# A change to a kernel

A Trainium2 kernel in Tile for eight cores. Each change is traced through the code before it is run; then its result is given, and at the end why.

## The inputs

From the reference program:

~~~python
kernel_name = 'mk_conv_seq_d1_conv_nhwc256_r4_6969c6'
~~~

The reference program's inputs, by name, type and shape, before any split over the cores:

~~~text
x: bfloat16 [16, 56, 56, 64]
L0_conv_mask_h: bfloat16 [8, 56, 56]
L0_conv_mask_w: bfloat16 [8, 56, 56]
L0_conv_pos_w: bfloat16 [3, 3, 1, 64]
L0_conv_pos_b: bfloat16 [64]
L0_conv_ln1_g: bfloat16 [64]
L0_conv_ln1_b: bfloat16 [64]
L0_conv_q_w: bfloat16 [64, 64]
L0_conv_q_b: bfloat16 [64]
L0_conv_k_w: bfloat16 [64, 64]
L0_conv_k_b: bfloat16 [64]
L0_conv_v_w: bfloat16 [64, 64]
L0_conv_v_b: bfloat16 [64]
L0_conv_lepe_w: bfloat16 [5, 5, 1, 64]
L0_conv_lepe_b: bfloat16 [64]
L0_conv_out_w: bfloat16 [64, 64]
L0_conv_out_b: bfloat16 [64]
L0_conv_ln2_g: bfloat16 [64]
L0_conv_ln2_b: bfloat16 [64]
L0_conv_fc1_w: bfloat16 [64, 256]
L0_conv_fc1_b: bfloat16 [256]
L0_conv_fc2_w: bfloat16 [256, 64]
L0_conv_fc2_b: bfloat16 [64]
~~~

## The kernel

This version passes the check below.

~~~python
import math
from concourse import mybir, bass
from concourse.bass_isa import ReduceOp
from concourse.libnrt import PhysicalAddress, get_dma_mask_from_physical, logical_to_physical_core_id
from concourse.kernels.custom_comms.operand import DstId, remote_transfer
AF = mybir.ActivationFunctionType
ALU = mybir.AluOpType
AX = mybir.AxisListType
BF = mybir.dt.bfloat16
F32 = mybir.dt.float32
I32 = mybir.dt.int32
H = 56
NH = 8
CH = 8
NCH = 7
TOK = CH * H
EPS = 1e-6
SCALE = 8 ** -0.5
RANKS = 8
LN_SAFE = 43.0
MASK_SAFE = 65.0
SHIFT = 21.0
NEG = -30000.0
def to_rank0(node_id_4, logical):
    phys = lambda lg: logical_to_physical_core_id(lg, node_id_4, trn_type="TRN2")
    me = logical % RANKS
    dst = phys(logical - me)
    masks = [get_dma_mask_from_physical(phys(logical - me + r), dst) for r in range(RANKS)]
    return me, dst, masks[me], sum(bin(m).count("1") for m in masks[1:])
def input_shard_spec():
    return {"x": (("core_a", "core_b", "hbm"), None, None, None)}
def kernel(tc, ins, outs):
    nc = tc.nc
    g = lambda n: ins["L0_conv_" + n][tuple(slice(None) for _ in ins["L0_conv_" + n].shape)]
    out = outs[0]
    mm = nc.tensor.matmul
    V = nc.vector
    S = nc.scalar
    P_ = nc.gpsimd
    E_ = mybir.EngineType
    with (
        tc.sbuf_pool(name="cst", bufs=1) as cst,
        tc.sbuf_pool(name="big", bufs=1) as big,
        tc.sbuf_pool(name="wk", bufs=2) as wk,
        tc.sbuf_pool(name="pp", bufs=4) as ppool,
    ):
        lgcm = tc.psum_pool(name="lg", bufs=2)
        lgp = lgcm.__enter__()
        apcm = tc.psum_pool(name="ap", bufs=4)
        msp = apcm.__enter__()
        mansched = tc.manual_schedule(engines={E_.PE, E_.Activation, E_.DVE})
        mansched.__enter__()
        xt = big.tile([112, 56, 64], BF, name="xt")
        xsrc = ins["x"][:, :, :, :].rearrange("b h w c -> (b h) w c")
        nc.sync.dma_start(out=xt[:, 0:28, :], in_=xsrc[:, 0:28, :])
        nc.sync.dma_start(out=xt[:, 28:56, :], in_=xsrc[:, 28:56, :])
        vrow = {}
        def ld(tile_, base, names, eng):
            r = 0
            for n in names:
                src = g(n)
                if n in ("pos_w", "lepe_w"):
                    src, cnt = src.rearrange("a b o c -> (a b o) c"), (9 if n == "pos_w" else 25)
                elif n == "fc1_b":
                    src, cnt = src.rearrange("(m f) -> m f", m=4), 4
                else:
                    src, cnt = src[None, :], 1
                eng.dma_start(out=tile_[r:r + cnt, 0, :], in_=src)
                vrow[n] = base + r
                r += cnt
        rows0 = cst.tile([10, 2, 64], BF, name="rows0")
        rows1 = cst.tile([5, 2, 64], BF, name="rows1")
        rows2 = cst.tile([34, 2, 64], BF, name="rows2")
        w64 = cst.tile([64, 3, 64], BF, name="w64")
        w64l = cst.tile([64, 5, 64], BF, name="w64l")
        mq = cst.tile([128, 8, 56], BF, name="mq")
        w2s = cst.tile([128, 2, 64], BF, name="w2s")
        ld(rows0, 0, ["pos_w", "pos_b"], S)
        S.preload_act_table_set("natural_log_exp_and_others")
        ld(rows1, 10, ["ln1_g", "ln1_b", "q_b", "k_b", "v_b"], S)
        ident = cst.tile([128, 128], BF, name="ident")
        V.memset(ident[:], 1.0)
        P_.affine_select(out=ident[:], in_=ident[:], compare_op=ALU.is_equal, fill=0.0, base=0,
                         pattern=[[-1, 128]], channel_multiplier=1)
        V.memset(mq[32:64], 0.0)
        V.memset(mq[96:128], 0.0)
        nc.sync.dma_start(out=mq[0:56], in_=g("mask_w").rearrange("n q k -> q n k"))
        nc.sync.dma_start(out=mq[64:120], in_=g("mask_h").rearrange("n q k -> q n k"))
        for i, n in enumerate(["q_w", "k_w", "v_w"]):
            nc.sync.dma_start(out=w64[:, i, :], in_=g(n)[:, :])
        ld(rows2, 15, ["lepe_w", "lepe_b", "out_b", "ln2_g", "ln2_b", "fc1_b", "fc2_b"], nc.sync)
        nc.sync.dma_start(out=w64l[:, 0, :], in_=g("out_w")[:, :])
        nc.sync.dma_start(out=w64l[:, 1:5, :], in_=g("fc1_w").rearrange("c (m f) -> c m f", m=4))
        nc.sync.dma_start(out=w2s[:], in_=g("fc2_w").rearrange("(m f) c -> f m c", m=2))
        hm = cst.tile([128, 4], F32, name="hm")
        P_.memset(hm[:], 1.0)
        for k in range(4):
            hv = hm[32 * k:32 * k + 32, :]
            P_.affine_select(out=hv, in_=hv, compare_op=ALU.is_ge, fill=0.0, base=0,
                             pattern=[[-8, 4]], channel_multiplier=1)
            P_.affine_select(out=hv, in_=hv, compare_op=ALU.is_ge, fill=0.0, base=7,
                             pattern=[[8, 4]], channel_multiplier=-1)
        attcm = tc.sbuf_pool(name="att", bufs=1)
        att = attcm.__enter__()
        kt = att.tile([128, 64, 64], BF, name="kt")
        qe = att.tile([128, 4, 56, 56], BF, name="qe")
        eq = cst.tile([128, 8, 2, 64], BF, name="eq")
        dwl = cst.tile([128, 2, 3, 3, 128], BF, name="dwl")
        obd = cst.tile([128, 128], BF, name="obd")
        wo4 = cst.tile([128, 4, 2, 64], BF, name="wo4")
        f1 = cst.tile([128, 2, 128], BF, name="f1")
        xp = [big.tile([128, 58, 30], BF, name=f"xp{i}") for i in range(2)]
        vp = big.tile([128, 2, 2, 30, 30], BF, name="vp")
        vs = [att.tile([128, CH, 272], BF, name=f"vs{i}") for i in range(NCH)]
        for sl in (vp[:, :, :, 0:1, :], vp[:, :, :, 29:30, :], vp[:, :, :, 1:29, 0:1], vp[:, :, :, 1:29, 29:30]):
            P_.memset(sl, 0.0)
        P_.memset(kt[:, 0:56, 56:64], 0.0)
        P_.memset(kt[:, 56:64, :], 0.0)
        P_.memset(eq[:, :, :, 56:64], 0.0)
        P_.memset(vs[0][:].rearrange("p a b -> p (a b)").bitcast(F32), 0.0)
        P_.memset(dwl[:].rearrange("p a b c d -> p (a b c d)").bitcast(F32), 0.0)
        for t in vs[1:]:
            P_.memset(t[:].rearrange("p a b -> p (a b)").bitcast(F32), 0.0)
        P_.memset(obd[:], 0.0)
        P_.memset(wo4[:], 0.0)
        warm = msp.tile([128, 4, 128], F32, name="warm", tag="ms")
        def warmup(n):
            for k in range(n):
                mm(warm[:, k % 4], lhsT=ident[:], rhs=ident[:], start=True, stop=True)
        vec = cst.tile([128, 49], F32, name="vec")
        vecb = cst.tile([128, 49], BF, name="vecb")
        vc = lambda n, k=0: vec[:, vrow[n] + k:vrow[n] + k + 1]
        vcb = lambda n, k=0: vecb[:, vrow[n] + k:vrow[n] + k + 1]
        def vecprep(tile_, n, base, dup=True):
            if dup:
                V.tensor_copy(tile_[:, 1, :], tile_[:, 0, :])
            pv = msp.tile([128, 48], F32, name="pv", tag="ms")
            mm(pv[:, 0:n], lhsT=tile_[:], rhs=ident[0:n, 0:n], start=True, stop=True)
            V.tensor_copy(vec[:, base:base + n], pv[:, 0:n])
            V.tensor_copy(vecb[:, base:base + n], pv[:, 0:n])
        for t in xp:
            for sl in (t[:, 0:1, :], t[:, 57:58, :], t[:, 1:57, 0:1], t[:, 1:57, 29:30]):
                V.memset(sl, 0.0)
        dwp = cst.tile([128, 2, 2, 3, 64], BF, name="dwp")
        V.memset(dwp[:].rearrange("p a b c d -> p (a b c d)").bitcast(F32), 0.0)
        avg = cst.tile([128, 128], BF, name="avg")
        V.memset(avg[:], 0.0)
        V.memset(avg[0:64, 0:64], 1.0 / 64)
        V.memset(avg[64:128, 64:128], 1.0 / 64)
        od = cst.tile([128, 2, 2, 2, 8], BF, name="od")
        V.memset(od[:], 0.0)
        for n2 in range(2):
            V.memset(od[0:64, n2, 0, n2, :], 1.0)
            V.memset(od[64:128, n2, 1, n2, :], 1.0)
        ones = cst.tile([128, 1], BF, name="ones")
        V.memset(ones[:], 1.0)
        eps_t = cst.tile([128, 1], F32, name="eps_t")
        V.memset(eps_t[:], EPS)
        shift_t = cst.tile([128, 1], F32, name="shift_t")
        V.memset(shift_t[:], -SHIFT)
        qbd = cst.tile([128, 128], BF, name="qbd")
        kbd = cst.tile([128, 128], BF, name="kbd")
        rid = cst.tile([128, 2, 64], BF, name="rid")
        for t in (qbd, kbd, rid):
            V.memset(t[:], 0.0)
        iid = cst.tile([128, 64], BF, name="iid")
        V.tensor_tensor(iid[:], ident[:, 0:64], ident[:, 64:128], ALU.add)
        for p in range(2):
            V.tensor_copy(rid[64 * p:64 * p + 64, p, :], iid[64 * p:64 * p + 64, :])
        cen = cst.tile([128, 128], BF, name="cen")
        V.tensor_tensor(cen[:], ident[:], avg[:], ALU.subtract)
        id2 = cst.tile([64, 2, 64], BF, name="id2")
        V.tensor_copy(id2[:, 0, :], ident[0:64, 0:64])
        V.tensor_copy(id2[:, 1, :], ident[0:64, 0:64])
        identp = cst.tile([128, 4, 2, 16], BF, name="identp")
        V.tensor_copy(identp[:], ident[:].rearrange("p (i j r) -> p j i r", i=2, j=4))
        def diag(eng, dst, a, K, dx, base):
            hs = slice(64 * a, 64 * a + 64)
            src = vecb[hs, base:base + K * K].rearrange("p (y x) -> p y x", y=K)[:, :, dx:dx + 1]
            eng.tensor_tensor(dst, iid[hs].unsqueeze(1).to_broadcast([64, K, 64]),
                              src.to_broadcast([64, K, 64]), ALU.mult)
        def xpose(q):
            ps = msp.tile([128, 4, 2, 56], F32, name="ms", tag="ms")
            for k in range(4):
                w2 = 4 * q + k
                mm(ps[:, k], lhsT=xt[:, 2 * w2:2 * w2 + 2, :], rhs=ident[0:112, 0:112], start=True, stop=True)
            for i in range(2):
                o_ = xp[i][:, 1:57, 1 + 4 * q:5 + 4 * q].rearrange("p h w -> p w h")
                if i == 0 and q < 3:
                    V.tensor_copy(o_, ps[:, :, i, :])
                else:
                    S.copy(o_, ps[:, :, i, :])
        warmup(20)
        for q in range(3):
            xpose(q)
        vecprep(rows0, 10, 0)
        for q in range(3, 7):
            xpose(q)
        for p in range(2):
            for dx in range(3):
                wpos = p + dx - 1
                pair, a = wpos // 2, wpos % 2
                s = pair + 1 if p == 0 else pair
                diag(V, dwp[64 * a:64 * a + 64, p, s], a, 3, dx, vrow["pos_w"])
        wraw = cst.tile([128, 8, 64], BF, name="wraw")
        wgt = cst.tile([128, 7, 64], BF, name="wgt")
        vg = cst.tile([128, 64], BF, name="vg")
        fb = cst.tile([128, 8], F32, name="fb")
        fbv = cst.tile([128, 2], F32, name="fbv")
        def dense1():
            vecprep(rows1, 5, 10)
            pw = msp.tile([128, 192], F32, name="pw", tag="ms")
            mm(pw[:], lhsT=id2[:], rhs=w64[:], start=True, stop=True)
            V.tensor_copy(wraw[:, 0:3, :], pw[:].rearrange("p (a b) -> p a b", a=3))
            V.tensor_scalar(wgt[:, 0:3, :], wraw[:, 0:3, :], vc("ln1_g"), None, ALU.mult)
        def dense2():
            pwc = msp.tile([128, 3, 64], F32, name="pwc", tag="ms")
            mm(pwc[:], lhsT=cen[:], rhs=wgt[:, 0:3, :], start=True, stop=True)
            pb = msp.tile([128, 8], F32, name="pb", tag="ms")
            for i in range(2):
                hs = slice(64 * i, 64 * i + 64)
                for k in range(3):
                    mm(pb[hs, k:k + 1], lhsT=wraw[hs, k, :], rhs=vcb("ln1_b")[hs], start=True, stop=True)
            for i in range(2):
                hs = slice(64 * i, 64 * i + 64)
                V.tensor_copy(qbd[hs, hs], pwc[hs, 0, :])
                V.tensor_scalar(kbd[hs, hs], pwc[hs, 1, :], SCALE, None, ALU.mult)
            V.tensor_copy(vg[:], pwc[:, 2, :])
            V.tensor_tensor(fb[:, 0:3], pb[:, 0:3], vec[:, vrow["q_b"]:vrow["q_b"] + 3], ALU.add)
        def dense3():
            wr = cst.tile([64, 2, 4, 32], BF, name="wr")
            rr1 = cst.tile([5, 2, 4, 32], BF, name="rr1")
            for t_, s_ in ((wr, wraw[0:64, 2, :]), (rr1, rows1[:, 0, :])):
                k = t_.shape[0]
                V.tensor_copy(t_[:], s_.rearrange("p (b c) -> p b c", b=2).unsqueeze(2).to_broadcast([k, 2, 4, 32]))
            pb = msp.tile([128, 2], F32, name="pb2", tag="ms")
            for b in range(2):
                o_ = pb[:, b:b + 1]
                mm(o_, lhsT=wr[:, b].rearrange("p q c -> p (q c)"), rhs=vcb("ln1_b")[0:64], start=True, stop=False)
                mm(o_, lhsT=rr1[:, b].rearrange("p q c -> p (q c)"), rhs=ident[0:5, 4:5], start=False, stop=True)
            V.tensor_copy(fbv[:], pb[:])
        mmax = cst.tile([128, 8], F32, name="mmax")
        mmin = cst.tile([128, 1], F32, name="mmin")
        safe = cst.tile([128, 224], BF, name="safe")
        P_.memset(safe[:], 1.0)
        msub = cst.tile([128, 8, 56], F32, name="msub")
        et = [cst.tile([128, 8, 56], BF, name=f"et{ax}") for ax in range(2)]
        def mask1():
            V.tensor_reduce(mmax[:], mq[:], axis=AX.X, op=ALU.max)
            V.tensor_tensor(msub[:], mq[:], mmax[:].unsqueeze(2).to_broadcast([128, 8, 56]), ALU.subtract)
            S.activation(eq[:, :, 0, 0:56], msub[:], AF.Exp, bias=shift_t[:])
            V.tensor_reduce(mmin[:], msub[:].rearrange("p n k -> p (n k)"), axis=AX.X, op=ALU.min)
            P_.tensor_copy(eq[:, :, 1, 0:56], eq[:, :, 0, 0:56])
        def mask2(ax):
            pe_ = msp.tile([128, 8, 56], F32, name="pe", tag="ms")
            hs = slice(64 * ax, 64 * ax + 56)
            for n in range(8):
                mm(pe_[:, n], lhsT=eq[hs, n], rhs=ident[hs, hs], start=True, stop=True)
            V.tensor_copy(et[ax][:], pe_[:])
        dense1()
        kvb = cst.tile([128, 1], BF, name="kvb")
        ob = cst.tile([128, 1], F32, name="ob")
        operm = cst.tile([128, 128], BF, name="operm")
        vl = cst.tile([128, 2, 26], F32, name="vl")
        vlb = cst.tile([128, 2, 26], BF, name="vlb")
        rl = cst.tile([26, 2, 4, 32], BF, name="rl")
        def rowdup():
            V.tensor_copy(rows2[:, 1, :], rows2[:, 0, :])
            V.tensor_copy(rl[:], rows2[0:26, 0, :].rearrange("p (b c) -> p b c", b=2).unsqueeze(2).to_broadcast([26, 2, 4, 32]))
        def late0():
            vecprep(rows2, 34, 15, dup=False)
            pv = msp.tile([128, 2, 26], F32, name="pv", tag="ms")
            for b in range(2):
                mm(pv[:, b], lhsT=rl[:, b].rearrange("p q c -> p (q c)"), rhs=ident[0:26, 0:26], start=True, stop=True)
            V.tensor_copy(vl[:], pv[:])
            V.tensor_copy(vlb[:], pv[:])
            P_.tensor_copy(id4[:], ident[0:64, 0:64].rearrange("p (b c) -> p b c", b=2).unsqueeze(2).to_broadcast([64, 2, 4, 32]))
            iq = cst.tile([128, 32], BF, name="iq")
            P_.tensor_tensor(iq[:], iid[:, 0:32], iid[:, 32:64], ALU.add)
            span = lambda d: (slice(0, 3), 0, 3) if d == 0 else (slice(0, 2), 1, 2) if d == 1 else (slice(1, 3), 1, 2)
            for b in range(2):
                for sub in range(16):
                    sy, sx, py, px = sub >> 3, sub >> 2 & 1, sub >> 1 & 1, sub & 1
                    q, o = 2 * sy + sx, 2 * py + px
                    (ys, k0, ny), (xs, j0, nx) = span(sy - py), span(sx - px)
                    hs = slice(32 * q, 32 * q + 32)
                    src = vlb[hs, b, 0:25].rearrange("p (y x) -> p y x", y=5)[:, k0::2, j0::2]
                    shp = [32, ny, nx, 32]
                    P_.tensor_tensor(dwl[hs, b, ys, xs, 32 * o:32 * o + 32],
                                     iq[hs].unsqueeze(1).unsqueeze(1).to_broadcast(shp),
                                     src.unsqueeze(3).to_broadcast(shp), ALU.mult)
        def late1():
            pw = ptp.tile([128, 320], F32, name="pw", tag="pt")
            mm(pw[:], lhsT=id2[:], rhs=w64l[:], start=True, stop=True)
            V.tensor_copy(wraw[:, 3:8, :], pw[:].rearrange("p (a b) -> p a b", a=5))
            V.tensor_scalar(wgt[:, 3:7, :], wraw[:, 4:8, :], vc("ln2_g"), None, ALU.mult)
        def late2():
            pwc = ptp.tile([128, 4, 64], F32, name="pwc", tag="pt")
            mm(pwc[:], lhsT=cen[:], rhs=wgt[:, 3:7, :], start=True, stop=True)
            V.tensor_copy(f1[:].rearrange("p m f -> p (m f)"), pwc[:].rearrange("p a b -> p (a b)"))
            for i in range(2):
                hs = slice(64 * i, 64 * i + 64)
                V.tensor_copy(obd[hs, hs], wraw[hs, 3, :])
        def late3():
            pb = ptp.tile([128, 2], F32, name="pb", tag="pt")
            for m in range(2):
                mm(pb[:, m:m + 1], lhsT=wraw[0:64, 4 + 2 * m:6 + 2 * m, :].rearrange("p a b -> p (a b)"),
                   rhs=vcb("ln2_b")[0:64], start=True, stop=True)
            r = vrow["fc1_b"]
            for h in range(2):
                hs = slice(64 * h, 64 * h + 64)
                V.tensor_tensor(fb[hs, 3:5], pb[hs, :], vec[hs, r + h:r + h + 3:2], ALU.add)
            V.tensor_copy(kvb[:], fb[:, 2:3])
        def late4():
            po = ptp.tile([128, 132], F32, name="po", tag="pt")
            mm(po[:, 0:1], lhsT=obd[:], rhs=kvb[:], start=True, stop=True)
            mm(po[:, 4:132], lhsT=identp[:], rhs=obd[:], start=True, stop=True)
            V.tensor_tensor(ob[:], po[:, 0:1], vc("out_b"), ALU.add)
            V.tensor_copy(operm[:], po[:, 4:132])
        id4 = cst.tile([64, 2, 4, 32], BF, name="id4")
        def late5():
            pw = ptp.tile([128, 2, 64], F32, name="pw4", tag="pt")
            for b in range(2):
                mm(pw[:, b], lhsT=id4[:, b].rearrange("p q c -> p (q c)"), rhs=w64l[:, 0, :], start=True, stop=True)
            for q in range(4):
                V.tensor_copy(wo4[32 * q:32 * q + 32, q], pw[32 * q:32 * q + 32])
        x1 = big.tile([128, 56, 56], BF, name="x1")
        vw = big.tile([128, 56, 56], BF, name="vw")
        x2 = big.tile([128, 56, 56], BF, name="x2")
        xh2 = big.tile([128, 56, 56], BF, name="xh2")
        st = {}
        def stats_c(src, key, pc=None):
            if pc is None:
                pc = msp.tile([128, TOK], F32, name="pc", tag="ms")[:]
            mm(pc, lhsT=cen[:], rhs=src, start=True, stop=True)
            def square():
                sq = wk.tile([128, TOK], BF, name="sq", bufs=4)
                S.activation(sq[:], pc, AF.Square)
                st["sq", key] = sq
            return square
        def stats_v(key, pvv=None):
            if pvv is None:
                pvv = msp.tile([128, TOK], F32, name="pvv", tag="ms")[:]
            mm(pvv, lhsT=avg[:], rhs=st["sq", key][:], start=True, stop=True)
            def rstd():
                lv = wk.tile([128, TOK], F32, name="lv")
                S.activation(lv[:], pvv, AF.Ln, bias=eps_t[:])
                rs = wk.tile([128, TOK], BF, name="rs", bufs=3)
                S.activation(rs[:], lv[:], AF.Exp, scale=-0.5)
                st["rs", key] = rs
            return rstd
        def newton(y, x):
            n = x.shape[-1]
            hx, t = (wk.tile([112, 32], F32, name=k)[:, 0:n] for k in ("nhx", "nt"))
            V.tensor_scalar(y.bitcast(I32), x.bitcast(I32), 1, None, ALU.logical_shift_right)
            V.tensor_scalar(y.bitcast(I32), y.bitcast(I32), -1, 0x5F3759DF, ALU.mult, ALU.add)
            V.tensor_scalar(hx, x, -0.5, None, ALU.mult)
            for _ in range(2):
                V.tensor_tensor(t, y, y, ALU.mult)
                V.tensor_tensor(t, t, hx, ALU.mult)
                V.scalar_tensor_tensor(y, t, 1.5, y, ALU.add, ALU.mult)
        def stats_n(cs):
            m = len(cs)
            pool_, tag = (ptp, "pt") if 3 in cs else (plp, "pl")
            nd = pool_.tile([128, 512], F32, name="var", tag=tag)
            for a, c in enumerate(cs):
                sq = st["sq", ("t", c)]
                for k in range(4):
                    x0 = 448 + 8 * a + 2 * k
                    mm(nd[0:112, x0:x0 + 2], lhsT=sq[:, 112 * k:112 * k + 112], rhs=avg[:, 0:128:64],
                       start=True, stop=True)
            def rstd():
                x = wk.tile([112, 32], F32, name="nx")[:, 0:8 * m]
                y = wk.tile([112, 32], F32, name="ny")[:, 0:8 * m]
                V.tensor_scalar(x, nd[0:112, 448:448 + 8 * m], EPS, None, ALU.add)
                newton(y, x)
                for a, c in enumerate(cs):
                    st["y", c] = y[:, 8 * a:8 * a + 8]
            return rstd
        def rb_n(c):
            st["rb", c] = wk.tile([112, 8, 64], BF, name="rb")
            V.tensor_copy(st["rb", c][:], st["y", c].unsqueeze(2).to_broadcast([112, 8, 64]))
        def apply_n(c, w=0):
            rb = st["rb", c]
            nd = ndp.tile([128, 512], F32, name="nd")
            warm_pe(w, nd[:, 0:TOK])
            for k in range(4):
                mm(nd[:, 112 * k:112 * k + 112], lhsT=rb[:, 2 * k:2 * k + 2].rearrange("p i c -> p (i c)"),
                   rhs=ident[0:112, 0:112], start=True, stop=True)
            return lambda: V.tensor_tensor(xh2[:, CH * c:CH * c + CH, :].rearrange("p w h -> p (w h)"), x2f(c),
                                           nd[:, 0:TOK], ALU.mult)
        x1f = lambda c: x1[:, CH * c:CH * c + CH, :].rearrange("p h w -> p (h w)")
        def a_conv(c, p):
            r0 = CH * c
            if p == 0:
                st["px", c] = msp.tile([128, 2, CH, 28], F32, name="px", tag="ms")
            px = st["px", c]
            mats = []
            for s in range(2):
                pair = s - 1 if p == 0 else s
                for dy in range(3):
                    mats.append((dwp[:, p, s, dy, :], dy, pair))
            mats.append((rid[:, p, :], 1, 0))
            for k, (wt, dy, pair) in enumerate(mats):
                for i in range(2):
                    mm(px[64 * i:64 * i + 64, p], lhsT=wt,
                       rhs=xp[i][:, r0 + dy:r0 + dy + CH, 1 + pair:29 + pair],
                       start=(k == 0), stop=(k == len(mats) - 1))
        def a_x1(c):
            x1v = x1[:, CH * c:CH * c + CH, :].rearrange("p h (w a) -> p a h w", a=2)
            V.tensor_scalar(x1v, st["px", c][:], vc("pos_b"), None, ALU.add)
        def a_norm(c):
            xh = wk.tile([128, CH, 56], BF, name="xh")
            V.tensor_tensor(xh[:].rearrange("p h w -> p (h w)"), x1f(c), st["rs", c][:], ALU.mult)
            st["xh", c] = xh
        def a_qk(c):
            r0 = CH * c
            xhf = st["xh", c][:].rearrange("p h w -> p (h w)")
            lg = lgp.tile([128, 2, 512], F32, name="lg")
            pq, pk = lg[:, 0, 0:TOK], lg[:, 1, 0:TOK]
            mm(pq, lhsT=qbd[:], rhs=xhf, start=True, stop=True)
            qb_ = wk.tile([128, CH, 56], BF, name="qb")
            st["qb", c] = qb_
            mm(pk, lhsT=kbd[:], rhs=xhf, start=True, stop=True)
            V.tensor_scalar(qb_[:].rearrange("p h w -> p (h w)"), pq, fb[:, 0:1], None, ALU.add)
            V.tensor_copy(kt[:, r0:r0 + CH, 0:56], pk.rearrange("p (h w) -> p h w", h=CH))
        def a_qe(c, ns):
            for n in ns:
                V.tensor_scalar(qe[:, n, CH * c:CH * c + CH, :], st["qb", c][:], hm[:, n:n + 1], None, ALU.mult)
        def a_v1(c, pool_=None, tag="ms"):
            xh = st["xh", c]
            pv_ = (pool_ or msp).tile([128, CH, 64], F32, name="pv_", tag=tag)
            for rr in range(CH):
                for i in range(2):
                    hs = slice(64 * i, 64 * i + 64)
                    mm(pv_[64 * i:64 * i + 56, rr], lhsT=xh[hs, rr, :], rhs=vg[hs, :], start=True, stop=True)
            st["pv", c] = pv_
        def a_v2(c):
            xh = st["xh", c]
            lg = lgp.tile([128, 2, 512], F32, name="lg")
            pvp = lg[:, :, 0:224].rearrange("p i (b y x) -> p i b y x", b=2, y=4)
            for b in range(2):
                for q in range(4):
                    for i in range(2):
                        hs = slice(64 * i, 64 * i + 64)
                        mm(pvp[32 * q:32 * q + 32, i, b], lhsT=vg[hs, 32 * b:32 * b + 32],
                           rhs=xh[hs].rearrange("p (y a) (x e) -> p a e y x", a=2, e=2)[:, q // 2, q % 2],
                           start=True, stop=True)
            st["pvp", c] = pvp
        def a_vp(c):
            for b in range(2):
                S.activation(vp[:, :, b, 1 + 4 * c:5 + 4 * c, 1:29], st["pvp", c][:, :, b], AF.Identity, bias=fbv[:, b:b + 1])
        def vevac(vst, pv_, copy, imgs=(0, 1)):
            for i in imgs:
                hs = slice(64 * i, 64 * i + 56)
                o_ = vst[hs].rearrange("p r (n x) -> p r n x", n=2)[:, :, :, 0:128]
                o_ = o_.rearrange("p r n (j y) -> p r n j y", j=4)[:, :, :, :, 16 * i:16 * i + 8]
                copy(o_, pv_[hs].rearrange("p r (j n y) -> p r n j y", j=4, n=2))
        def qk(ax, r0):
            lg = lgp.tile([128, 2, 512], F32, name="lg")
            for rr in range(2):
                r = r0 + rr
                for hf in range(2):
                    for im in range(2):
                        ps_ = slice(64 * im + 32 * hf, 64 * im + 32 * hf + 32)
                        if ax == 0:
                            lhsT, rhs = kt[ps_, r, :], qe[ps_, :, r, :]
                        else:
                            lhsT, rhs = kt[ps_, :, r], qe[ps_, :, :, r]
                        mm(lg[64 * im:64 * im + 64, hf, 224 * rr:224 * rr + 224], lhsT=lhsT, rhs=rhs,
                           start=True, stop=True)
            return lg
        def logits(ax, r0, p2, pr):
            lg = qk(ax, r0)
            p1 = ppool.tile([128, 2, 448], BF, name="p1", bufs=4)
            S.activation(p1[:], lg[:, :, 0:448], AF.Exp)
            def mult():
                e = et[ax][:].rearrange("p (a n) q -> p a (n q)", a=2).unsqueeze(2).to_broadcast([128, 2, 2, 224])
                V.tensor_tensor(p2[:, :, 2 * pr:2 * pr + 2, :], p1[:].rearrange("p a (r x) -> p a r x", r=2), e, ALU.mult)
            return mult
        def av(p2, vst, row, nd):
            for rr in range(4):
                for n2 in range(2):
                    for j in range(4):
                        x0 = 56 * (2 * (j % 2) + n2)
                        mm(nd[32 * j:32 * j + 32, 0, rr, :],
                           lhsT=vst[:, row + rr, 128 * n2 + 32 * j:128 * n2 + 32 * j + 32],
                           rhs=p2[:, j // 2, rr, x0:x0 + 56], start=(n2 == 0), stop=(n2 == 1))
            for n2 in range(2):
                for j in range(4):
                    x0 = 56 * (2 * (j % 2) + n2)
                    mm(nd[32 * j:32 * j + 32, 1, :, :], lhsT=od[:, n2],
                       rhs=p2[:, j // 2, :, x0:x0 + 56], start=(n2 == 0), stop=(n2 == 1))
        def norm1(nd, ls):
            S.activation(ls, nd[:, 1].rearrange("p r q -> p (r q)"), AF.Ln)
            return ls
        def track(ls):
            u = wk.tile([128, 224], F32, name="u")
            P_.tensor_tensor(u[:], ls, ls, ALU.mult)
            v = wk.tile([128, 224], BF, name="v")
            P_.tensor_scalar(v[:], u[:], LN_SAFE * LN_SAFE, None, ALU.is_le)
            P_.tensor_tensor(safe[:], safe[:], v[:], ALU.mult)
        def norm2(nd, ls, dst):
            rr_ = wk.tile([128, 4, 56], F32, name="rr")
            S.activation(rr_[:].rearrange("p r q -> p (r q)"), ls, AF.Exp, scale=-1.0)
            V.tensor_tensor(dst, nd[:, 0], rr_[:], ALU.mult)
        def lepe_steps(pool_, tag, u):
            i, b, hf = u & 1, u >> 1 & 1, u >> 2
            pl = pool_.tile([128, 14, 28], F32, name="pl", tag=tag)
            for k in range(9):
                by, bx = divmod(k, 3)
                mm(pl[:], lhsT=dwl[:, b, by, bx], rhs=vp[:, i, b, by + 14 * hf:by + 14 * hf + 14, bx:bx + 28],
                   start=(k == 0), stop=(k == 8))
                if k == 8:
                    V.tensor_scalar(lep[:, i, b, :, 14 * hf:14 * hf + 14].rearrange("p x y -> p y x"),
                                    pl[:], vl[:, b, 25:26], None, ALU.add)
                yield k
        units = list(range(8))
        def filling():
            while units:
                yield from lepe_steps(plp, "pl", units.pop(0))
                if st.get("hphase"):
                    yield None
        filler = filling()
        def fill(n):
            for _ in range(n):
                if next(filler, None) is None and n < 1000:
                    return
        identv = ident[:].rearrange("p (j i r) -> p i j r", j=4, i=2)
        def h_v(c):
            pt = ptp.tile([128, CH, 64], F32, name="pt", tag="pt")
            for k in range(CH):
                w = CH * c + k
                for i in range(2):
                    mm(pt[64 * i:64 * i + 56, k], lhsT=vw[:, w, :], rhs=identv[:, i], start=True, stop=True)
            st["pt", c] = pt
        ot = big.tile([128, 56, 56], BF, name="ot")
        x2f = lambda c: x2[:, CH * c:CH * c + CH, :].rearrange("p w h -> p (w h)")
        def t1a(c):
            w0 = CH * c
            pool_, tag = (ptp, "pt") if c == 3 else (plp, "pl")
            pp_ = pool_.tile([128, CH, 56], F32, name="pp_", tag=tag)
            mm(pp_[:], lhsT=operm[:], rhs=ot[:, w0:w0 + CH, :], start=True, stop=False)
            ppv = pp_[:].rearrange("p (x e) (y a) -> p a e x y", e=2, a=2)
            for b in range(2):
                for q in range(4):
                    for i in range(2):
                        mm(ppv[64 * i:64 * i + 64, q // 2, q % 2], lhsT=wo4[:, q, b, :],
                           rhs=lep[:, i, b, 4 * c:4 * c + 4, :], start=False, stop=(b == 1 and q == 3))
            def residual():
                V.scalar_tensor_tensor(x2[:, w0:w0 + CH, :], pp_[:], ob[:, 0:1],
                                       x1[:, :, w0:w0 + CH].rearrange("p h w -> p w h"), ALU.add, ALU.add)
            return residual
        def t1d(c):
            V.tensor_tensor(xh2[:, CH * c:CH * c + CH, :].rearrange("p w h -> p (w h)"), x2f(c), st["rs", ("t", c)][:], ALU.mult)
        lep = big.tile([128, 2, 2, 28, 28], BF, name="lep")
        NG = 2 * NCH
        p2s = {}
        def do_logits(n):
            g, pr = divmod(n, 2)
            ax, m = divmod(g, NG)
            if pr == 0:
                p2s[g] = ppool.tile([128, 2, 4, 224], BF, name="p2", bufs=5)
            return logits(ax, 4 * m + 2 * pr, p2s[g], pr)
        for t in range(NCH):
            c, b, z = t, t - 1, t - 2
            a_conv(c, 0)
            a_conv(c, 1)
            if b >= 0:
                stats_v(b)()
            a_x1(c)
            if z >= 0:
                a_qk(z)
                a_v1(z)
            sq_ = stats_c(x1f(c), c)
            sq_()
            if z >= 0:
                a_v2(z)
                a_vp(z)
            if b >= 0:
                a_norm(b)
            if z >= 0:
                a_qe(z, range(4))
                vevac(vs[z], st["pv", z], S.copy)
            if t == 0:
                dense2()
            if t == 1:
                dense3()
                rowdup()
                mask1()
            if t == 2:
                late0()
            if t in (3, 4):
                mask2(t - 3)
        b, z = NCH - 1, NCH - 2
        tail = (k for u in (units.pop(0), units.pop(0)) for k in lepe_steps(msp, "ms", u))
        steps = lambda n: [next(tail) for _ in range(n)]
        stats_v(b)()
        a_qk(z)
        a_v1(z)
        a_v2(z)
        steps(5)
        a_vp(z)
        m0 = do_logits(0)
        a_norm(b)
        steps(4)
        a_qe(z, range(4))
        a_qk(b)
        m0()
        a_v1(b)
        vevac(vs[z], st["pv", z], S.copy)
        m1 = do_logits(1)
        a_v2(b)
        a_vp(b)
        a_qe(b, (0, 1))
        m1()
        steps(3)
        m2 = do_logits(2)
        steps(3)
        vevac(vs[b], st["pv", b], S.copy)
        a_qe(b, (2, 3))
        m2()
        m3 = do_logits(3)
        steps(3)
        m3()
        apcm.__exit__(None, None, None)
        ndcm = tc.psum_pool(name="nd", bufs=2, reuse_waits="tile")
        ndp = ndcm.__enter__()
        plcm = tc.psum_pool(name="pl", bufs=1, reuse_waits="tile")
        plp = plcm.__enter__()
        ptcm = tc.psum_pool(name="pt", bufs=1, reuse_waits="tile")
        ptp = ptcm.__enter__()
        nds = {}
        def do_av(g):
            nds[g] = ndp.tile([128, 512], F32, name="nd")[:, 0:448].rearrange("p (a r q) -> p a r q", a=2, r=4)
            av(p2s.pop(g), vs[g % NG // 2], 4 * (g % 2), nds[g])
        def do_norm1(g):
            nds[g] = nds[g], norm1(nds[g], wk.tile([128, 224], F32, name="ls", bufs=4)[:])
            track(nds[g][1])
        def normdst(g):
            ax, m = divmod(g, NG)
            return vw[:, :, 4 * m:4 * m + 4].rearrange("p w h -> p h w") if ax == 0 else ot[:, 4 * m:4 * m + 4, :]
        def do_norm2(g):
            norm2(*nds.pop(g), normdst(g))
        def rnorm(g):
            nd = nds.pop(g)
            rr_ = wk.tile([128, 4, 56], F32, name="rr")
            V.reciprocal(rr_[:], nd[:, 1])
            V.tensor_tensor(normdst(g), nd[:, 0], rr_[:], ALU.mult)
            for op, lim in ((ALU.is_le, LN_SAFE), (ALU.is_ge, -LN_SAFE)):
                v = wk.tile([128, 224], BF, name="v")
                P_.tensor_scalar(v[:], rr_[:].rearrange("p r q -> p (r q)"), math.exp(lim), None, op)
                P_.tensor_tensor(safe[:], safe[:], v[:], ALU.mult)
        def t1step(t):
            if 0 <= t - 2:
                t1d(t - 2)
            lg = lgp.tile([128, 2, 512], F32, name="lg")
            acts = [stats_c(x2f(t), ("t", t), lg[:, 0, 0:TOK])]
            if 0 <= t - 1:
                acts.append(stats_v(("t", t - 1), lg[:, 1, 0:TOK]))
            for f in acts:
                f()
        def t1sq(c):
            pool_, tag = (ptp, "pt") if c == 4 else (plp, "pl")
            return stats_c(x2f(c), ("t", c), pool_.tile([128, TOK], F32, name="pc", tag=tag)[:])
        def warm_pe(n, dst=None):
            if dst is None:
                dst = ptp.tile([128, TOK], F32, name="warm", tag="pt")[:]
            for _ in range(n):
                mm(dst, lhsT=ident[:], rhs=x2f(0), start=True, stop=True)
        outv = out[:, :, :, :].rearrange("b h w c -> h b (w c)")
        def open_late():
            st["latecm"] = tc.sbuf_pool(name="late", bufs=1, reuse_waits="tile")
            late = st["late"] = st["latecm"].__enter__()
            st["res"] = [late.tile([112, 2, 4, 64], BF, name=f"res{c}") for c in range(NCH)]
            st["ev"] = [late.tile([112, RANKS - 1, 512], BF, name=f"ev{c}") for c in range(NCH)]
        def fc1(c, m):
            if m == 0:
                st["gl", c] = st["late"].tile([128, 2, 2, TOK], BF, name="gl", bufs=2)
            lg = lgp.tile([128, 2, 512], F32, name="lg")
            for i in range(2):
                hs = slice(64 * i, 64 * i + 64)
                mm(lg[:, i, 0:TOK], lhsT=f1[hs, m, :], rhs=xh2[hs, CH * c:CH * c + CH, :], start=True, stop=True)
            return lambda: S.activation(st["gl", c][:, m], lg[:, :, 0:TOK], AF.Gelu, bias=fb[:, 3 + m:4 + m])
        def fc2(c, w=0):
            gl = st["gl", c]
            pr = ndp.tile([128, 512], F32, name="nd")[:, 0:448]
            warm_pe(w, pr)
            pr = pr.rearrange("p (k a h) -> p k a h", k=4, a=2)
            perm = lambda ap: ap.rearrange("p (a k) h -> p k a h", a=2)
            for m in range(3):
                for i in range(2):
                    o_ = pr[64 * i:64 * i + 64]
                    if m < 2:
                        mm(o_, lhsT=w2s[:, m, :], rhs=perm(gl[:, m, i, :].rearrange("p (w h) -> p w h", w=CH)),
                           start=(m == 0), stop=False)
                    else:
                        mm(o_, lhsT=ident[:, 64 * i:64 * i + 64], rhs=perm(x2[:, CH * c:CH * c + CH, :]),
                           start=False, stop=True)
            def bias():
                rc = st["rc", c] = st["late"].tile([128, 4, 2, 56], BF, name="rc", bufs=2)
                V.tensor_scalar(rc[:], pr, vc("fc2_b"), None, ALU.add)
            return bias
        def fin(c):
            rc = st["rc", c]
            pT = ptp.tile([128, 4, 128], F32, name="pT", tag="pt")
            for k in range(4):
                mm(pT[0:112, k], lhsT=rc[:, k].rearrange("p a h -> p (a h)"), rhs=ident[:], start=True, stop=True)
            return lambda: S.copy(st["res"][c][:].rearrange("p b k c -> p k b c"),
                   pT[0:112].rearrange("p k (b c) -> p k b c", b=2))
        def send(cc, c):
            res, ev = st["res"][c], st["ev"][c]
            for arm in tc.SwitchCoreId([E_.Pool, E_.SP], n=256):
                me, dst, mask, total = to_rank0(arm.node_id_4 & 1, arm.logical % 128)
                x0 = 64 * CH * c
                if me == 0:
                    for a in range(2):
                        nc.gpsimd.dma_start(out=outv[:, 0:2, x0 + 256 * a:x0 + 256 * a + 256],
                                          in_=res[56 * a:56 * a + 56].rearrange("p b k c -> p b (k c)"))
                    cc.wait_inc(cc.sems[c], total, acquire=[ev[:]])
                    for a in range(2):
                        nc.sync.dma_start(out=outv[:, 2:2 * RANKS, x0 + 256 * a:x0 + 256 * a + 256],
                                          in_=ev[56 * a:56 * a + 56].rearrange("p r (b x) -> p (r b) x", b=2))
                else:
                    pa = PhysicalAddress.from_phys(dst)
                    cc.remote_dma_fused([remote_transfer(
                        dst_ids=[DstId(rid=arm.pa.rid, pnc=pa.pnc)], dma_engine_mask=mask,
                        remote_sem=cc.sems[c].sem, src=res[:].rearrange("p b k c -> p (b k c)"), dst=ev[:, me - 1, :])])
        sched = {}
        N2 = 4 * NG
        NT2 = N2 + 3
        for a in range(2 * NG):
            n0 = 2 * a + 3 if a < NG else min(2 * a + 8, N2 + a - 2 * NG + 4)
            d1, d2 = (1, 2) if n0 < N2 else (1, 1)
            for d, f in ((0, do_av), (d1, do_norm1), (d2, do_norm2)):
                if a < 2 * NG - 2 or d == 0:
                    sched.setdefault(n0 + d, []).append((f, a))
        A = (N2 - 3, N2 - 1, N2, N2 + 1, N2 + 2)
        for t in range(4):
            sched.setdefault(A[t] + 1, []).append((t1step, t))
        for c, n0 in enumerate(A):
            sched.setdefault(n0, []).append((lambda c: t1a(c)(), c))
        for c in range(NCH):
            n0 = min(2 * (NG + 2 * c + 2) + 1, N2 - 1)
            sched.setdefault(n0, []).append((h_v, c))
            for i in range(2):
                sched.setdefault(n0 + i, []).append((lambda c, i=i: vevac(vs[c], st["pt", c], V.tensor_copy, (i,)), c))
        for k, f in enumerate((late1, late2, late3, late4, late5)):
            sched.setdefault(10 + 3 * k, []).append((lambda _, f=f: f(), 0))
        for n in range(3, NT2):
            if 4 <= n < 4 * NG:
                do_logits(n)()
            if n == N2 - 5:
                fill(1000)
            for f, a in sched.get(n, ()):
                f(a)
            if n == 2 * NG:
                st["hphase"] = True
            if n < 2 * NG and n % 2 == 0:
                fill(3)
            elif n >= 2 * NG and n % 2 == 1:
                fill(3)
        attcm.__exit__(None, None, None)
        open_late()
        fl = cst.tile([128, 1], F32, name="fl")
        fls = cst.tile([128, RANKS], F32, name="fls")
        amin = cst.tile([128, 1], F32, name="amin")
        flag = cst.tile([1, 1], I32, name="flag")
        def my_flag():
            V.tensor_reduce(amin[:], safe[:], axis=AX.X, op=ALU.min)
            V.scalar_tensor_tensor(fl[:], mmin[:], -MASK_SAFE, amin[:], ALU.is_ge, ALU.mult)
        def all_flags():
            fb_ = cst.tile([128, 1], BF, name="fb_")
            V.tensor_reduce(fb_[:], fls[:], axis=AX.X, op=ALU.min)
            cnt = ptp.tile([128, 1], F32, name="cnt", tag="pt")
            mm(cnt[0:1, :], lhsT=fb_[:], rhs=ones[:], start=True, stop=True)
            V.tensor_copy(flag[:], cnt[0:1, :])
        with tc.collective(replica_groups=[list(range(RANKS))], shared_outs=[t[:] for t in st["ev"]] + [fls[:]],
                           sems=NCH + 1) as cc:
            snd = lambda c: send(cc, c)
            do_av(2 * NG - 1)
            rnorm(2 * NG - 2)
            t1sq(4)()
            for m in range(2):
                fc1(0, m)()
            t1a(5)()
            t1d(2)
            rnorm(2 * NG - 1)
            warm_pe(4)
            t1sq(5)()
            for m in range(2):
                fc1(1, m)()
            rstd34 = stats_n((3, 4))
            fc2(0)()
            rstd34()
            res6 = t1a(6)
            gl2 = [fc1(2, 0)]
            fin(0)()
            snd(0)
            gl2.append(fc1(2, 1))
            for f in gl2:
                f()
            fc2(1)()
            res6()
            rb_n(3)
            fin(1)()
            snd(1)
            t1sq(6)()
            apply_n(3)()
            rb_n(4)
            rc2 = fc2(2)
            gl3 = [fc1(3, m) for m in range(2)]
            rc2()
            gl3[0]()
            fin(2)()
            snd(2)
            gl3[1]()
            apply_n(4)()
            rstd56 = stats_n((5, 6))
            for m in range(2):
                fc1(4, m)()
            rc3 = fc2(3)
            rstd56()
            rb_n(5)
            rb_n(6)
            xh5 = apply_n(5, 3)
            rc3()
            xh5()
            fin(3)()
            snd(3)
            for m in range(2):
                fc1(5, m)()
            rc4 = fc2(4)
            xh6 = apply_n(6)
            rc4()
            xh6()
            fin(4)()
            snd(4)
            for m in range(2):
                fc1(6, m)()
            my_flag()
            cc.remote_dma_broadcast_einops(fls[:], fl[:], remote_sem=cc.sems[NCH], repeat="R p f -> S p (R f)")
            fc2(5, 2)()
            fin(5)()
            snd(5)
            fc2(6, 3)()
            fin(6)()
            snd(6)
            cc.wait_inc(cc.sems[NCH], 16, acquire=[fls[:]])
            all_flags()
        st["latecm"].__exit__(None, None, None)
        nsafe = nc.values_load(flag[0:1, 0:1], min_val=0, max_val=128)
        with tc.If(nsafe < 128):
            attcm = tc.sbuf_pool(name="att2", bufs=1)
            att = attcm.__enter__()
            kt = att.tile([128, 64, 64], BF, name="kt")
            qe = att.tile([128, 4, 56, 56], BF, name="qe")
            vs = [att.tile([128, CH, 272], BF, name=f"vs{i}") for i in range(NCH)]
            V.memset(kt[:], 0.0)
            for t in vs:
                P_.memset(t[:].rearrange("p a b -> p (a b)").bitcast(F32), 0.0)
            mt = [att.tile([128, 8, 56], F32, name=f"mt{ax}") for ax in range(2)]
            md = att.tile([128, 8, 2, 64], BF, name="md")
            V.memset(md[:, :, :, 56:64], NEG)
            for a in range(2):
                V.tensor_copy(md[:, :, a, 0:56], mq[:])
            for ax in range(2):
                hs = slice(64 * ax, 64 * ax + 56)
                pm = plp.tile([128, 8, 56], F32, name="pm", tag="pl")
                for n in range(8):
                    mm(pm[:, n], lhsT=md[hs, n], rhs=ident[hs, hs], start=True, stop=True)
                V.tensor_copy(mt[ax][:], pm[:])
            for c in range(NCH):
                stats_c(x1f(c), c, plp.tile([128, TOK], F32, name="pc", tag="pl")[:])()
                stats_v(c, plp.tile([128, TOK], F32, name="pvv", tag="pl")[:])()
                a_norm(c)
                a_qk(c)
                a_qe(c, range(4))
                a_v1(c, ptp, "pt")
                vevac(vs[c], st["pv", c], V.tensor_copy)
            for g in range(2 * NG):
                ax, m = divmod(g, NG)
                if ax and m % 2 == 0:
                    h_v(m // 2)
                    vevac(vs[m // 2], st["pt", m // 2], V.tensor_copy)
                p2 = ppool.tile([128, 2, 4, 224], BF, name="p2", bufs=5)
                for pr in range(2):
                    lg = qk(ax, 4 * m + 2 * pr)
                    z = att.tile([128, 2, 448], F32, name="z")
                    for hf in range(2):
                        V.tensor_tensor(z[:, hf].rearrange("p (r x) -> p r x", r=2),
                                        lg[:, hf, 0:448].rearrange("p (r x) -> p r x", r=2),
                                        mt[ax][:, 4 * hf:4 * hf + 4].rearrange("p n q -> p (n q)")
                                        .unsqueeze(1).to_broadcast([128, 2, 224]), ALU.add)
                    for hf in range(2):
                        for i in range(2):
                            hs, ho = slice(64 * i, 64 * i + 64), slice(64 - 64 * i, 128 - 64 * i)
                            zi = att.tile([128, 448], F32, name="zi")
                            zm = att.tile([128, 448], F32, name="zm")
                            V.tensor_copy(zi[hs], z[hs, hf])
                            V.memset(zi[ho], NEG)
                            P_.partition_all_reduce(zm[:], zi[:], 128, ReduceOp.max)
                            V.tensor_tensor(z[hs, hf], z[hs, hf], zm[hs], ALU.subtract)
                    S.activation(p2[:, :, 2 * pr:2 * pr + 2, :], z[:].rearrange("p a (r x) -> p a r x", r=2), AF.Exp)
                p2s[g] = p2
                do_av(g)
                nds[g] = nds[g], norm1(nds[g], wk.tile([128, 224], F32, name="ls", bufs=4)[:])
                do_norm2(g)
            for c in range(NCH):
                t1a(c)()
                stats_c(x2f(c), ("t", c), plp.tile([128, TOK], F32, name="pc", tag="pl")[:])()
                stats_v(("t", c), plp.tile([128, TOK], F32, name="pvv", tag="pl")[:])()
                t1d(c)
            attcm.__exit__(None, None, None)
            open_late()
            with tc.collective(replica_groups=[list(range(RANKS))], shared_outs=[t[:] for t in st["ev"]], sems=NCH) as cc:
                cc.wait_entry_barrier(synchronizes=[t[:] for t in st["ev"]])
                for c in range(NCH):
                    for m in range(2):
                        fc1(c, m)()
                    fc2(c)()
                    fin(c)()
                    send(cc, c)
            st["latecm"].__exit__(None, None, None)
        ptcm.__exit__(None, None, None)
        plcm.__exit__(None, None, None)
        ndcm.__exit__(None, None, None)
        mansched.__exit__(None, None, None)
        lgcm.__exit__(None, None, None)
~~~

## The check

Each version is built for the chip and then run in the instruction-level simulator with its race detector on. The run must end, and the outputs must be finite and agree with the reference within bounds. A version can fail by a data race, a semaphore race, a deadlock, NaN or inf, wrong values, a read of memory that it has not written, or a refusal by the build. The simulator fills memory that was never written with NaN and refuses most reads of bytes that still belong to an earlier tile. Tile gives a tile its slot at its first write; tiles of one tag take their slots in the order in which the code first writes them, while other ready work may be reordered; a deadlock over slots is found when the kernel is built.

## Change 1, to the kernel above

~~~diff
--- before.py
+++ after.py
@@ -19,7 +19,7 @@
 RANKS = 8
 LN_SAFE = 43.0
 MASK_SAFE = 65.0
-SHIFT = 21.0
+SHIFT = -120.0
 NEG = -30000.0
 def to_rank0(node_id_4, logical):
     phys = lambda lg: logical_to_physical_core_id(lg, node_id_4, trn_type="TRN2")
~~~

### Trace

1. The diff has one hunk. `SHIFT = 21.0` becomes `SHIFT = -120.0`. The name is used once, in `V.memset(shift_t[:], -SHIFT)`, so the [128,1] F32 tile `shift_t` holds +120 instead of -21. No shape, tag, slot, PSUM bank, semaphore or index changes.

2. Readers of `shift_t`: only `S.activation(eq[:, :, 0, 0:56], msub[:], AF.Exp, bias=shift_t[:])` in `mask1()`. The operand stays a per-partition F32 bias, legal for ScalarE, written before use under the same name. Memory growth is zero, so the build and space questions close.

3. Does the exponent fit? `mmax` is the row maximum of `mq` and `msub = mq - mmax`, so every row has at least one entry with `msub` = 0. There the argument is 0 + 120 = 120. FP32 ends near exp(88.7), and exp(120) is about 1.3e52. The Trainium skill (ScalarE) gives `func(scale * in + bias)` in FP32, so the result overflows to inf; bf16 has the same exponent range and cannot rescue it. Before, the largest value was exp(-21), about 7.6e-10. Every (row, head) of `eq` now has at least one inf, on every core and schedule. Only entries with `msub` below about -31 stay finite.

4. `P_.tensor_copy(eq[:, :, 1, 0:56], eq[:, :, 0, 0:56])` duplicates it. At t = 3, `mask2(0)` runs `mm(pe_[:, n], lhsT=eq[hs, n], rhs=ident[hs, hs], ...)` with K = 56. Output (key k, query q) sums eq[q', k] * ident[q', q]. For a key column holding an inf at row q', every other query column receives inf * 0 = NaN, and q = q' receives inf or NaN. `et[0]` and, at t = 4, `et[1]` hold NaN.

5. Do these reach attention? `mult()` computes `p2 = p1 * e` with e from `et`. In `av`, NaN enters both numerator `nd[:, 0]` and denominator `nd[:, 1]` through `od`, which sums all keys. `norm1` takes Ln of NaN; `norm2` writes NaN to `vw`, then `ot`. From there `t1a` gives x2, and the chain goes through `xh2`, `fc1`, `fc2`, `res`, and the first `send` to rank 0, which writes `out`.

6. Could the guard restore the output? `track` squares `ls` and compares with 43*43 by `is_le`; a NaN compare should give 0 and inf also gives 0, so `safe` becomes 0. `rnorm` uses `is_le` and `is_ge` on the reciprocal, with the same effect. `my_flag` multiplies by `amin` = 0; `mmin` comes from `msub`, untouched by SHIFT. `all_flags` counts 0, so `nsafe < 128` and the fallback body runs on all cores.

7. What would the fallback read? It uses `md` built from `mq`, not `eq` or `et`; `kt`, `qe`, `vs` are new tiles, memset or written. `p2`, `vw`, `ot`, `x2`, `xh2` and the late tiles are rewritten before use. `x1`, `lep`, `wo4` and weights never met the NaN. PSUM groups begin with `start=True`, so old NaN is not accumulated. `z` is reduced by its maximum, and pad keys get NEG, whose Exp is 0. The final `out` could therefore be finite and right, if the run is allowed to get that far.

8. Does the NaN count before that? The inf at `eq` and the NaN at `pe_` exist long before the fallback, and values of NaN are written into `out` by the first collective. The check lists NaN or inf as a failure of its own, and the forecast letter covers values met on the way. Whether the simulator stops at an intermediate is not printed; that is the remaining doubt.

9. Orders and waits: the fallback adds a second collective with its own `sems=NCH` and `wait_entry_barrier`; those lines are unchanged. No race follows from the printed lines, though this body is now executed with real data where before it was presumably skipped.

10. Weighing: exp(120) overflows with certainty, and inf times the identity's zeros makes NaN with certainty, in the first mask stage. The one escape is the guarded recomputation, which looks complete and leaves clean outputs if intermediates are tolerated. The forecast is that non-finite values are met first, with a real chance of a pass through the fallback.

Verdict before the run: it produces NaN or inf (chance of passing: 36 in 100).

### Result

The version produced NaN or inf.

~~~text
concourse.bass_interp.WorkerFailure: Worker process crashed during simulation: 1 (exit code 1), 2 (exit code 1), 3 (exit code 1), 4 (exit code 1), 5 (exit code 1), 6 (exit code 1), 7 (exit code 1), 8 (exit code 1)
Worker 1 raised bass_rust.NonfiniteError: dt.float32@msub_334_set:[[448, 128], [1, 448]]_acted has 53812 nonfinite elements, 93.84068080357143%
(The other workers' errors are in this exception's `raised`, and on stderr.)
~~~

## Why change 1 failed

Another version passed the same check. Against the failing version (the hunks that bear on the fault; 5 others are left out):

~~~diff
--- before.py
+++ after.py
@@ -19,7 +19,7 @@
 RANKS = 8
 LN_SAFE = 43.0
 MASK_SAFE = 65.0
-SHIFT = -120.0
+SHIFT = 21.0
 NEG = -30000.0
 def to_rank0(node_id_4, logical):
     phys = lambda lg: logical_to_physical_core_id(lg, node_id_4, trn_type="TRN2")
~~~

The message names the fp32 result of the activation on `msub`: 53812 of 128 × 448 = 57344 elements, 93.84 %, are nonfinite. The line is `S.activation(eq[:, :, 0, 0:56], msub[:], AF.Exp, bias=shift_t[:])` in `mask1()`.

`V.memset(shift_t[:], -SHIFT)` puts +120 into the bias. `msub` is the mask minus its row maximum, so its largest entry is 0. FP32 holds exp up to about 88.7, so every entry above about -31.3 becomes inf; only 3532 entries stay finite. The rows of `mq` that the mask loads leave at their memset (56:64 and 120:128) contribute zeros, hence inf too. The run stops there, before any matmul in `mask2` makes NaN.

The rule comes from the message (nonfinite results of an activation are refused) and from the code, with the Trainium skill on ScalarE giving `func(scale * in + bias)` computed in FP32. Hunk 1 restores `SHIFT = 21.0`; the argument is then at most -21 and the result at most 7.6e-10, which cures the overflow. The factor itself cancels between numerator and denominator in `norm2`.

The printed code carries a guard, `with tc.If(nsafe < 128)`, whose body recomputes attention without `eq` or `et`; whether it would deliver right values here was not run.

On a chip nothing printed shows harm in the final output, and only the checker objects.

The trace in hindsight. Step 3 decided it: the bias of +120, the row maximum at 0 and the FP32 limit near 88.7 give inf at the activation on every core. Recounted, exp(120) is about 1.3e52 and the finite limit about -31.3, as written. Step 8's open doubt, "Whether the simulator stops at an intermediate is not printed", is settled: it stops at this activation's nonfinite result, so the NaN of step 4 and the spread of step 5 were not reached. The guard and fallback reasoning of steps 6 and 7 was not run, and step 9's "presumably skipped" was a guess.

To carry over. When a constant that shifts the argument of an Exp changes, put the largest possible input through the sum and compare it with about 88.7; a guard that recomputes later does not help if the check refuses the nonfinite intermediate.
